# A change to a kernel

A Trainium2 kernel in Tile for eight cores. Each change is traced through the code before it is run; then its result is given, and at the end why.

## The reference

~~~python
import numpy as np
import jax
import jax.numpy as jnp
def _softmax(x, axis=-1):
    return jax.nn.softmax(x, axis=axis)
def _gelu(x):
    return jax.nn.gelu(x, approximate=True)
def _silu(x):
    return jax.nn.silu(x)
def _sigmoid(x):
    return jax.nn.sigmoid(x)
def _layernorm(x, axis=-1, eps=1e-05):
    m = jnp.mean(x, axis=axis, keepdims=True)
    v = jnp.var(x, axis=axis, keepdims=True)
    return (x - m) / jnp.sqrt(v + eps)
def _scatter_add(tgt, idx, src, axis=0):
    return tgt.at[idx].add(src)
def _segment_sum(src, seg, n):
    return jax.ops.segment_sum(src, seg, n)
kernel_name = 'mk_seq_preln_d1_jaxref_r8_dd4255'
def setup_float32(seed: int=0):
    np.random.seed(seed)
    _w = jnp.asarray
    def _L0_attn_setup():
        import jax, jax.numpy as jnp
        import numpy as np
        import math
        B_SZ, T, D_IN, D_OUT, N = (8, 512, 128, 128, 64)
        RMIN, RMAX, MAX_PHASE = (0.9, 1.0, 6.283)
        key = jax.random.key(0)
        ks = jax.random.split(key, 9)
        x = jax.random.normal(ks[0], (B_SZ, T, D_IN), dtype=jnp.float32)
        u1 = jax.random.uniform(ks[1], (N,), dtype=jnp.float32)
        u2 = jax.random.uniform(ks[2], (N,), dtype=jnp.float32)
        nu_log = jnp.log(-0.5 * jnp.log(u1 * (RMAX + RMIN) * (RMAX - RMIN) + RMIN ** 2))
        theta_log = jnp.log(MAX_PHASE * u2)
        lam_mod = jnp.exp(-jnp.exp(nu_log))
        gamma_log = jnp.log(jnp.sqrt(1.0 - jnp.square(lam_mod)))
        B_re = jax.random.normal(ks[3], (N, D_IN), dtype=jnp.float32) / math.sqrt(2 * D_IN)
        B_im = jax.random.normal(ks[4], (N, D_IN), dtype=jnp.float32) / math.sqrt(2 * D_IN)
        C_re = jax.random.normal(ks[5], (D_OUT, N), dtype=jnp.float32) / math.sqrt(N)
        C_im = jax.random.normal(ks[6], (D_OUT, N), dtype=jnp.float32) / math.sqrt(N)
        D = jax.random.normal(ks[7], (D_OUT, D_IN), dtype=jnp.float32) / math.sqrt(D_IN)
        return {'x': x, 'nu_log': nu_log, 'theta_log': theta_log, 'gamma_log': gamma_log, 'B_re': B_re, 'B_im': B_im, 'C_re': C_re, 'C_im': C_im, 'D': D}
    _L0_attn_in = _L0_attn_setup()
    def _L0_ffn_setup():
        import jax, jax.numpy as jnp
        import numpy as np
        B, T, C = (2, 64, 128)
        I = 512
        E = 8
        K = 2
        key = jax.random.key(0)
        ks = jax.random.split(key, 8)
        s = 0.02
        return {'x': jax.random.normal(ks[0], (B, T, C), jnp.float32), 'Wr1': jax.random.normal(ks[1], (C, C // 4), jnp.float32) * s, 'br1': jnp.zeros((C // 4,), jnp.float32), 'Wr2': jax.random.normal(ks[2], (C // 4, E), jnp.float32) * s, 'br2': jnp.zeros((E,), jnp.float32), 'Ws1': jax.random.normal(ks[3], (C, I), jnp.float32) * s, 'bs1': jnp.zeros((I,), jnp.float32), 'Ws2': jax.random.normal(ks[4], (I, C), jnp.float32) * s, 'bs2': jnp.zeros((C,), jnp.float32), 'We1': jax.random.normal(ks[5], (E, C, I), jnp.float32) * s, 'be1': jnp.zeros((E, I), jnp.float32), 'We2': jax.random.normal(ks[6], (E, I, C), jnp.float32) * s, 'be2': jnp.zeros((E, C), jnp.float32)}
    _L0_ffn_in = _L0_ffn_setup()
    _d = {'L0_attn_x': _L0_attn_in['x'], 'L0_attn_nu_log': _L0_attn_in['nu_log'], 'L0_attn_theta_log': _L0_attn_in['theta_log'], 'L0_attn_gamma_log': _L0_attn_in['gamma_log'], 'L0_attn_B_re': _L0_attn_in['B_re'], 'L0_attn_B_im': _L0_attn_in['B_im'], 'L0_attn_C_re': _L0_attn_in['C_re'], 'L0_attn_C_im': _L0_attn_in['C_im'], 'L0_attn_D': _L0_attn_in['D'], 'L0_ffn_Wr1': _L0_ffn_in['Wr1'], 'L0_ffn_br1': _L0_ffn_in['br1'], 'L0_ffn_Wr2': _L0_ffn_in['Wr2'], 'L0_ffn_br2': _L0_ffn_in['br2'], 'L0_ffn_Ws1': _L0_ffn_in['Ws1'], 'L0_ffn_bs1': _L0_ffn_in['bs1'], 'L0_ffn_Ws2': _L0_ffn_in['Ws2'], 'L0_ffn_bs2': _L0_ffn_in['bs2'], 'L0_ffn_We1': _L0_ffn_in['We1'], 'L0_ffn_be1': _L0_ffn_in['be1'], 'L0_ffn_We2': _L0_ffn_in['We2'], 'L0_ffn_be2': _L0_ffn_in['be2']}
    _x0 = _d['L0_attn_x']
    _d['L0_attn_x'] = jax.random.normal(jax.random.fold_in(jax.random.key(0), 1), (2, 1024, 128), dtype=_x0.dtype)
    del _x0
    return _d
def reference_float32(L0_attn_x, L0_attn_nu_log, L0_attn_theta_log, L0_attn_gamma_log, L0_attn_B_re, L0_attn_B_im, L0_attn_C_re, L0_attn_C_im, L0_attn_D, L0_ffn_Wr1, L0_ffn_br1, L0_ffn_Wr2, L0_ffn_br2, L0_ffn_Ws1, L0_ffn_bs1, L0_ffn_Ws2, L0_ffn_bs2, L0_ffn_We1, L0_ffn_be1, L0_ffn_We2, L0_ffn_be2):
    def _L0_attn_ref(x, nu_log, theta_log, gamma_log, B_re, B_im, C_re, C_im, D):
        import jax, jax.numpy as jnp
        import numpy as np
        import math
        B_SZ, T, D_IN, D_OUT, N = (8, 512, 128, 128, 64)
        RMIN, RMAX, MAX_PHASE = (0.9, 1.0, 6.283)
        lam = jnp.exp(-jnp.exp(nu_log) + 1j * jnp.exp(theta_log))
        gamma = jnp.exp(gamma_log)
        Bmat = B_re + 1j * B_im
        Bu = jnp.einsum('bti,ni->btn', x.astype(Bmat.dtype), Bmat) * gamma
        A = jnp.broadcast_to(lam, Bu.shape)
        def combine(e1, e2):
            a1, b1 = e1
            a2, b2 = e2
            return (a1 * a2, a2 * b1 + b2)
        _, states = jax.lax.associative_scan(combine, (A, Bu), axis=1)
        Cmat = C_re + 1j * C_im
        y = jnp.einsum('btn,on->bto', states, Cmat).real + jnp.einsum('bti,oi->bto', x, D)
        return y
    def _L0_ffn_ref(x, Wr1, br1, Wr2, br2, Ws1, bs1, Ws2, bs2, We1, be1, We2, be2):
        import jax, jax.numpy as jnp
        import numpy as np
        B, T, C = (2, 64, 128)
        I = 512
        E = 8
        K = 2
        Bb, Tt, Cc = x.shape
        xf = x.reshape(-1, Cc)
        logits = jax.nn.relu(xf @ Wr1 + br1) @ Wr2 + br2
        gates = jax.nn.softmax(logits, axis=-1)
        tg, ti = jax.lax.top_k(gates, K)
        tg = jax.nn.softmax(tg / K, axis=-1)
        out = jax.nn.silu(xf @ Ws1 + bs1) @ Ws2 + bs2
        for e in range(E):
            h = jax.nn.silu(xf @ We1[e] + be1[e]) @ We2[e] + be2[e]
            w = jnp.sum(tg * (ti == e), axis=-1)
            out = out + w[:, None] * h
        return out.reshape(Bb, Tt, Cc)
    x = L0_attn_x
    x = x + _L0_attn_ref(_layernorm(x, axis=-1), L0_attn_nu_log, L0_attn_theta_log, L0_attn_gamma_log, L0_attn_B_re, L0_attn_B_im, L0_attn_C_re, L0_attn_C_im, L0_attn_D)
    x = x + _L0_ffn_ref(_layernorm(x, axis=-1), L0_ffn_Wr1, L0_ffn_br1, L0_ffn_Wr2, L0_ffn_br2, L0_ffn_Ws1, L0_ffn_bs1, L0_ffn_Ws2, L0_ffn_bs2, L0_ffn_We1, L0_ffn_be1, L0_ffn_We2, L0_ffn_be2)
    return x
_drawn_inputs = setup_float32
def setup_float32(seed=0):
    import zlib
    import numpy as np
    out = dict(_drawn_inputs(seed))
    spreads = {'L0_ffn_br1': (0.0, 0.666),
     'L0_ffn_br2': (0.0, 0.1),
     'L0_ffn_bs1': (0.0, 0.566),
     'L0_ffn_bs2': (0.0, 0.1),
     'L0_ffn_be1': (0.0, 0.8),
     'L0_ffn_be2': (0.0, 0.1)}
    factors = {'L0_ffn_Wr1': 3.188}
    for name, (base, spread) in spreads.items():
        noise = np.random.default_rng([zlib.crc32(name.encode()), seed]).standard_normal(out[name].shape)
        drawn = base * np.exp(spread * noise) if base else spread * noise
        out[name] = jnp.asarray(drawn.astype(out[name].dtype))
    for name, factor in factors.items():
        out[name] = (out[name] * factor).astype(out[name].dtype)
    return out
def setup_inputs():
    return {k: jnp.asarray(v).astype(jnp.bfloat16) for k, v in setup_float32(0).items()}
def reference(**inputs):
    out = reference_float32(**{k: v.astype(jnp.float32) for k, v in inputs.items()})
    return jax.tree.map(lambda v: v.astype(jnp.bfloat16), out)
~~~

## The kernel

This version passes the check below.

~~~python
import math
import concourse.bass as bass
import concourse.tile as tile
from concourse import mybir
from concourse.libnrt import (
    PhysicalAddress,
    get_dma_mask_from_physical,
    logical_to_physical_core_id,
)
F32 = mybir.dt.float32
BF16 = mybir.dt.bfloat16
I32 = mybir.dt.int32
U32 = mybir.dt.uint32
AF = mybir.ActivationFunctionType
OP = mybir.AluOpType
ET = mybir.EngineType
N_ARMS = 512
CHUNK = 256
LN_EPS = 1e-5
def input_shard_spec():
    return {"L0_attn_x": ("core_a", ("core_b", "hbm"), None)}
def _phys(arm, rank):
    base = arm.logical - arm.logical % 8
    node = int(arm) // 128
    lg = base + rank
    return logical_to_physical_core_id(lg % 128, node & 1, trn_type="TRN2")
def _route(arm, rank):
    dst = PhysicalAddress.from_phys(_phys(arm, rank))
    mask = get_dma_mask_from_physical(arm.pa.phys % 128, dst.phys)
    return dst, mask
def _lowest(mask, n):
    out = 0
    for e in range(16):
        if mask >> e & 1 and n:
            out |= 1 << e
            n -= 1
    return out
def kernel(tc: tile.TileContext, ins: dict, outs: list) -> None:
    nc = tc.nc
    I = {k.replace("L0_attn_", "").replace("L0_ffn_", "f_"): v for k, v in ins.items()}
    out = outs[0]
    sb = tc.sbuf_pool(name="sb", bufs=1)
    ps = tc.psum_pool(name="ps", bufs=1)
    with sb as pool, ps as pp, nc.allow_low_precision(reason="bf16 activations"), \
            nc.allow_non_contiguous_dma(reason="small params"):
        _body(tc, nc, I, out, pool, pp)
def _body(tc, nc, I, out, pool, pp):
    groups = [list(range(8))]
    recv = pool.tile([128, 8, 2, 128], BF16, name="recv")
    gin = pool.tile([128, 3], BF16, name="gin")
    order = {ET.PE, ET.Activation, ET.DVE, ET.Pool, ET.SP}
    with tc.manual_schedule(engines=order):
        _work(tc, nc, I, out, pool, pp, recv, gin, groups)
def _work(tc, nc, I, out, pool, pp, recv, gin, groups):
    V, S, G, T, SP = nc.vector, nc.scalar, nc.gpsimd, nc.tensor, nc.sync
    E = 9
    def sbt(shape, dt, name):
        return pool.tile(shape, dt, name=name)
    def pst(shape, dt, tag):
        return pp.tile(shape, dt, name=tag, tag=tag, bufs={"A": 4, "B": 3, "D": 1}[tag])
    def spin(n):
        t = pst([128, 128], F32, "D")
        for _ in range(n):
            T.matmul(t[:], dz[:], dz[:], start=True, stop=True)
    lam = sbt([128, 3], BF16, "lam")
    x_sb = sbt([128, 2, 128], BF16, "x_sb")
    bcat = sbt([128, 128], BF16, "bcat")
    ccat = sbt([128, 128], BF16, "ccat")
    d_sb = sbt([128, 128], BF16, "d_sb")
    w1 = sbt([128, E, 512], BF16, "w1")
    w1t = sbt([128, E, 512], BF16, "w1t")
    w2 = sbt([128, E, 4, 128], BF16, "w2")
    wr1 = sbt([128, 32], BF16, "wr1")
    wr1t = sbt([128, 32], BF16, "wr1t")
    wr2 = sbt([33, 8], BF16, "wr2")
    b2 = sbt([E, 128], BF16, "b2")
    def dup(v):
        a = v[:]
        return bass.AP(a.tensor, a.offset, [[0, 2], [1, 64], [1, 1]])
    def row(v):
        return v[:].rearrange("(o i) -> o i", o=1)
    G.dma_start(out=bcat[64:128, :], in_=I["B_im"][:, :])
    SP.dma_start(out=x_sb[:], in_=I["x"][0].rearrange("(h p) f -> p h f", p=128))
    SP.dma_start(out=lam[:, 0:1], in_=dup(I["theta_log"]))
    SP.dma_start(out=bcat[0:64, :], in_=I["B_re"][:, :])
    SP.dma_start(out=lam[:, 1:2], in_=dup(I["nu_log"]))
    SP.dma_start(out=lam[:, 2:3], in_=dup(I["gamma_log"]))
    sched1 = (1, 2, 3, 0, 4, 5, 6, 7, 8)
    def load_w1(e, n=1):
        if e:
            SP.dma_start(out=w1[:, e:e + n, :], in_=I["f_We1"][e - 1:e - 1 + n].rearrange("e c i -> c e i"))
        else:
            SP.dma_start(out=w1[:, 0, :], in_=I["f_Ws1"][:, :])
    def load_w2(e, n=1):
        if e:
            SP.dma_start(out=w2[:, e:e + n],
                         in_=I["f_We2"][e - 1:e - 1 + n].rearrange("e (p b) c -> p e b c", b=4))
        else:
            SP.dma_start(out=w2[:, 0], in_=I["f_Ws2"].rearrange("(p b) c -> p b c", b=4))
    load_w1(1, 2)
    SP.dma_start(out=ccat[:, 0:64], in_=I["C_re"][:, :])
    SP.dma_start(out=ccat[:, 64:128], in_=I["C_im"][:, :])
    SP.dma_start(out=d_sb[:], in_=I["D"][:, :])
    load_w1(3, 2)
    load_w1(0)
    SP.dma_start(out=wr1[:], in_=I["f_Wr1"][:, :])
    SP.dma_start(out=wr1t[127:128, :], in_=row(I["f_br1"]))
    SP.dma_start(out=w1t[127:128, 1:9, :], in_=I["f_be1"][:, :].rearrange("(o e) i -> o e i", o=1))
    SP.dma_start(out=w1t[127:128, 0, :], in_=row(I["f_bs1"]))
    SP.dma_start(out=wr2[0:32, :], in_=I["f_Wr2"][:, :])
    SP.dma_start(out=wr2[32:33, :], in_=row(I["f_br2"]))
    load_w1(5, 2)
    load_w1(7, 2)
    load_w2(1, 2)
    load_w2(3, 2)
    load_w2(0)
    load_w2(5, 2)
    load_w2(7, 2)
    iq = sbt([128, 256], BF16, "iq")
    ident = iq[:, 0:128]
    proj = sbt([128, 128], BF16, "proj")
    cst = sbt([128, 8], F32, "cst")
    sg = sbt([128, 2], F32, "sg")
    zx = sbt([128, 256], BF16, "zx")
    r1 = sbt([33, 256], BF16, "r1")
    wgt = sbt([128, 2, 9], BF16, "wgt")
    stat = sbt([128, 2, 9], F32, "stat")
    stat2 = sbt([128, 2, 9], F32, "stat2")
    warm = sbt([128, 1], F32, "warm")
    dz = sbt([128, 128], BF16, "dz")
    V.memset(dz[:], 0.0)
    V.memset(cst[:, 0:1], math.pi / 2)
    S.activation(warm[:], cst[:, 0:1], AF.Silu)
    V.memset(iq[:], 0.0)
    V.memset(cst[:, 1:2], math.e)
    V.memset(cst[:, 2:3], math.exp(-1.0))
    V.memset(cst[:, 3:5], -0.5)
    V.memset(cst[:, 5:6], 256.0)
    V.memset(cst[:, 6:7], 0.0)
    V.memset(sg[:], -1.0)
    V.memset(sg[0:64, 0:1], 1.0)
    for st in (stat, stat2):
        V.memset(st[:, :, 6:9], 0.0)
        V.memset(st[:, :, 8:9], 128 * LN_EPS)
    V.memset(proj[:], 0.0)
    V.memset(gin[:], 0.0)
    V.memset(wgt[:], 1.0)
    V.memset(zx[:], 1.0)
    V.memset(r1[32:33, :], 1.0)
    def fill(dst, ncol, base, val):
        G.affine_select(out=dst, in_=dst, pattern=[[-1, ncol]], compare_op=OP.not_equal,
                        fill=val, base=base, channel_multiplier=1)
    tpos = sbt([128, 256], F32, "tpos")
    for arm in tc.SwitchCoreId([ET.Pool], n=N_ARMS):
        G.iota(tpos[:], pattern=[[1, 256]], base=CHUNK * (arm.logical % 4), channel_multiplier=0,
               allow_small_or_imprecise_dtypes=True)
    fill(ident, 128, 0, 1.0)
    fill(iq[:, 128:192], 64, -64, 1.0)
    fill(iq[:, 192:256], 64, 0, -1.0)
    fill(proj[:], 128, 0, 1.0)
    G.affine_select(out=proj[:], in_=proj[:], pattern=[[0, 128]], compare_op=OP.not_equal,
                    fill=-1.0, base=-127, channel_multiplier=1)
    tsc = sbt([128, 256], F32, "tsc")
    V.tensor_scalar(out=tsc[:], in0=tpos[:], scalar1=1.0 / (2 * math.pi), scalar2=None, op0=OP.mult)
    spin(32)
    par = sbt([128, 8], F32, "par")
    mv1 = sbt([128, 2, 2], F32, "mv1")
    rstd = sbt([128, 2], F32, "rstd")
    kint = sbt([128, 256], I32, "kint")
    frac = sbt([128, 2, 256], F32, "frac")
    cs = sbt([128, 2, 256], BF16, "cs")
    G.tensor_tensor(out=par[:, 0:1], in0=cst[:, 1:2], in1=lam[:, 0:1], op=OP.pow)
    for j in range(2):
        V.bn_stats(out=stat[:, j, 0:6], in_=x_sb[:, j])
    for j in range(2):
        V.bn_aggr(out=mv1[:, j], in_=stat[:, j])
    G.tensor_tensor(out=rstd[:], in0=mv1[:, :, 1], in1=cst[:, 3:5], op=OP.pow)
    xc = sbt([128, 2, 128], BF16, "xc")
    for j in range(2):
        V.tensor_scalar(out=xc[:, j], in0=x_sb[:, j], scalar1=mv1[:, j, 0:1], scalar2=None, op0=OP.subtract)
    V.tensor_scalar(out=kint[:], in0=tsc[:], scalar1=par[:, 0:1], scalar2=None, op0=OP.mult)
    V.scalar_tensor_tensor(out=frac[:, 1], in0=tsc[:], scalar=par[:, 0:1], in1=kint[:],
                           op0=OP.mult, op1=OP.subtract)
    G.tensor_tensor(out=par[:, 1:2], in0=cst[:, 1:2], in1=lam[:, 1:2], op=OP.pow)
    wT = pst([128, 256], F32, "B")
    T.matmul(wT[:], bcat[:], iq[:], start=True, stop=True)
    bu = sbt([128, 2, 128], BF16, "bu")
    G.tensor_tensor(out=par[:, 3:4], in0=cst[:, 2:3], in1=par[:, 1:2], op=OP.pow)
    xh = sbt([128, 2, 128], BF16, "xh")
    xT_ps = pst([128, 2, 128], BF16, "B")
    xT = sbt([128, 256], BF16, "xT")
    spin(2)
    S.copy(bu[:].rearrange("p k n -> p (k n)"), wT[:])
    for j in range(2):
        V.tensor_scalar(out=xh[:, j], in0=xc[:, j], scalar1=rstd[:, j:j + 1], scalar2=None, op0=OP.mult)
        T.transpose(xT_ps[:, j], xh[:, j], ident)
    S.activation(cs[:, 1], frac[:, 1], AF.Sin, scale=2 * math.pi)
    S.activation(frac[:, 0], frac[:, 1], AF.Abs)
    V.tensor_copy(out=xT[:], in_=xT_ps[:].rearrange("p h t -> p (h t)"))
    S.activation(cs[:, 0], frac[:, 0], AF.Sin, scale=-2 * math.pi, bias=cst[:, 0:1])
    uv = pst([128, 2, 256], F32, "A")
    spin(3)
    for k in (1, 0):
        T.matmul(uv[:, k], bu[:, k], xT[:], start=True, stop=True)
    enter = tc.collective(replica_groups=groups, shared_outs=[gin[:]], sems=1, alternate_barrier_sems=True)
    cc = enter.__enter__()
    G.tensor_tensor(out=par[:, 2:3], in0=cst[:, 1:2], in1=lam[:, 2:3], op=OP.pow)
    gam = sbt([128, 2], F32, "gam")
    G.tensor_tensor(out=gam[:], in0=sg[:], in1=par[:, 2:3].to_broadcast([128, 2]), op=OP.mult)
    G.tensor_tensor(out=par[:, 4:5], in0=par[:, 3:4], in1=cst[:, 5:6], op=OP.pow)
    iota8 = sbt([128, 2, 8], F32, "iota8")
    G.iota(iota8[:], pattern=[[0, 2], [1, 8]], base=0, channel_multiplier=0,
           allow_small_or_imprecise_dtypes=True)
    rf = sbt([128, 128], F32, "rf")
    rpow = sbt([128, 256], BF16, "rpow")
    V.tensor_tensor_scan(out=rf[:, 0:32], data0=par[:, 3:4].to_broadcast([128, 32]),
                         data1=cst[:, 6:7].to_broadcast([128, 32]),
                         initial=1.0, op0=OP.mult, op1=OP.add)
    for n in (32, 64):
        S.activation(rf[:, n:2 * n], rf[:, 0:n], AF.Copy, scale=rf[:, n - 1:n])
    S.copy(rpow[:, 0:128], rf[:])
    S.activation(rpow[:, 128:256], rf[:], AF.Copy, scale=rf[:, 127:128])
    csr = sbt([128, 2, 256], BF16, "csr")
    rot = sbt([128, 2, 256], BF16, "rot")
    for k in (1, 0):
        V.tensor_tensor(out=rot[:, k], in0=uv[:, k], in1=cs[:, k], op=OP.mult)
    win = sbt([128, 256], BF16, "win")
    V.tensor_tensor(out=win[:], in0=rot[:, 0], in1=rot[:, 1], op=OP.add)
    gs = sbt([128, 256], BF16, "gs")
    V.tensor_tensor_scan(out=gs[:], data0=par[:, 3:4].to_broadcast([128, 256]), data1=win[:],
                         initial=0.0, op0=OP.mult, op1=OP.add)
    for arm in tc.SwitchCoreId([ET.Pool], n=N_ARMS):
        rank = arm.logical % 8
        q = rank % 4
        if q == 3:
            cc.wait_entry_barrier(synchronizes=[gin[:]])
        for d in range(1, 4 - q):
            dst, mask = _route(arm, rank + d)
            cc.remote_dma(gin[:, 3 - d:4 - d], gs[:, 255:256], remote_sem=cc.sems[0],
                          pid=dst.pnc, routing_id=dst.rid, dma_engine_mask=_lowest(mask, 2))
        if q:
            cc.wait_inc(cc.sems[0], 2 * q, acquire=[gin[:]])
    enter.__exit__(None, None, None)
    def fold_mm(e):
        wp = pst([128, 512], F32, "A")
        T.matmul(wp[:], proj[:], w1[:, e], start=True, stop=True)
        return wp
    def fold(e, eng):
        wp = fold_mm(e)
        if eng is S:
            S.copy(w1t[0:127, e], wp[0:127])
        else:
            V.tensor_copy(out=w1t[0:127, e], in_=wp[0:127])
    cT = pst([128, 2, 128], BF16, "B")
    T.transpose(cT[:, 0], ccat[:], ident)
    T.transpose(cT[0:64, 1], ccat[:, 64:128], ident)
    T.transpose(cT[64:128, 1], ccat[:, 0:64], ident)
    dTp = pst([128, 128], BF16, "B")
    T.transpose(dTp[:], d_sb[:], ident)
    kc = sbt([128, 2, 128], BF16, "kc")
    for k in range(2):
        S.activation(kc[:, k], cT[:, k], AF.Copy, scale=gam[:, k:k + 1])
    dT = sbt([128, 128], BF16, "dT")
    S.copy(dT[:], dTp[:])
    fold(1, S)
    fold(2, S)
    fold(3, S)
    fold(4, S)
    spin(4)
    ypt = [pst([128, 128], F32, "B") for _ in range(2)]
    yp = [t[:] for t in ypt]
    pcs = sbt([128, 2, 256], BF16, "pcs")
    for k in range(2):
        V.tensor_tensor(out=pcs[:, k], in0=cs[:, k], in1=gs[:], op=OP.mult)
    for k in range(2):
        V.tensor_tensor(out=csr[:, k], in0=cs[:, k], in1=rpow[:], op=OP.mult)
    def toks(t, h):
        return t[:, h * 128:(h + 1) * 128]
    for j, y in enumerate(yp):
        T.matmul(y, ident, x_sb[:, j], start=True, stop=False)
        T.matmul(y, toks(xT[:], j), dT[:], start=False, stop=False)
        T.matmul(y, toks(pcs[:, 0], j), kc[:, 0], start=False, stop=False)
        T.matmul(y, toks(pcs[:, 1], j), kc[:, 1], start=False, stop=False)
    wr2h = sbt([33, 8], BF16, "wr2h")
    wrp = pst([128, 32], F32, "B")
    T.matmul(wrp[:], proj[:], wr1[:], start=True, stop=True)
    S.copy(wr1t[0:127, :], wrp[0:127, :])
    spin(6)
    g0 = sbt([128, 3], F32, "g0")
    V.tensor_tensor_scan(out=g0[:], data0=par[:, 4:5].to_broadcast([128, 3]), data1=gin[:],
                         initial=0.0, op0=OP.mult, op1=OP.add)
    kg = sbt([128, 2, 128], BF16, "kg")
    for k in range(2):
        V.tensor_scalar(out=kg[:, k], in0=kc[:, k], scalar1=g0[:, 2:3], scalar2=None, op0=OP.mult)
        for j, y in enumerate(yp):
            T.matmul(y, toks(csr[:, k], j), kg[:, k], start=False, stop=(k == 1))
    mv2 = sbt([128, 2, 2], F32, "mv2")
    rs2 = sbt([128, 2], F32, "rs2")
    yc = sbt([128, 2, 128], BF16, "yc")
    xn = sbt([128, 2, 128], BF16, "xn")
    acc = sbt([128, 2, 128], F32, "acc")
    for h in range(2):
        V.bn_stats(out=stat2[:, h, 0:6], in_=yp[h])
    for h in range(2):
        V.bn_aggr(out=mv2[:, h], in_=stat2[:, h])
    G.tensor_tensor(out=rs2[:], in0=mv2[:, :, 1], in1=cst[:, 3:5], op=OP.pow)
    G.dma_start(out=b2[0:8, :], in_=I["f_be2"][:, :])
    G.dma_start(out=b2[8:9, :], in_=row(I["f_bs2"]))
    ya = pst([128, 2, 128], F32, "B")
    for h in range(2):
        for a in range(2):
            o = ya[64 * a:64 * a + 64, h]
            pick = slice(128 * h + a, 128 * h + 128, 2)
            T.matmul(o, ident[:, a::2], x_sb[:, h], start=True, stop=False)
            T.matmul(o, xT[:, pick], dT[:], start=False, stop=False)
            for k in range(2):
                T.matmul(o, pcs[:, k, pick], kc[:, k], start=False, stop=False)
            for k in range(2):
                T.matmul(o, csr[:, k, pick], kg[:, k], start=False, stop=(k == 1))
    fold(0, S)
    fold(5, S)
    f6 = fold_mm(6)
    for h in range(2):
        V.tensor_scalar(out=yc[:, h], in0=yp[h], scalar1=mv2[:, h, 0:1], scalar2=None, op0=OP.subtract)
    V.tensor_scalar(out=wr2h[:], in0=wr2[:], scalar1=0.5, scalar2=None, op0=OP.mult)
    zp = [pst([128, 128], F32, t) for t in "DB"]
    perm = ident.rearrange("p (m a) -> p a m", a=2)
    V.tensor_scalar(out=xn[:, 0], in0=yc[:, 0], scalar1=rs2[:, 0:1], scalar2=None, op0=OP.mult)
    V.tensor_scalar(out=xn[:, 1], in0=yc[:, 1], scalar1=rs2[:, 1:2], scalar2=None, op0=OP.mult)
    for h in range(2):
        T.matmul(zp[h][:].rearrange("p (a m) -> p a m", a=2), xn[:, h], perm, start=True, stop=True)
    f7 = fold_mm(7)
    f8 = fold_mm(8)
    V.tensor_copy(out=zx[0:127, 0:128], in_=zp[0][0:127, :])
    S.copy(zx[0:127, 128:256], zp[1][0:127, :])
    S.copy(w1t[0:127, 6], f6[0:127])
    V.tensor_copy(out=w1t[0:127, 7], in_=f7[0:127])
    hss, hsh = {}, {}
    def up_mm(e, g):
        hp = pst([128, 2, 256], F32, "A")
        for k in range(2):
            T.matmul(hp[:, k], w1t[:, e, 2 * g + k::4], zx[:], start=True, stop=True)
        return hp
    def up(e, g):
        up_act(e, g, up_mm(e, g))
    def up_act(e, g, hp):
        hs = pool.tile([128, 2, 256], BF16, name="hs", tag="hs", bufs=12)
        S.activation(hs[:], hp[:], AF.Silu)
        hss[e, g] = hs
    def up_half(e, h):
        hp = pst([128, 4, 128], F32, "A")
        for b in range(4):
            T.matmul(hp[:, b], w1t[:, e, b::4], toks(zx[:], h), start=True, stop=True)
        hs = pool.tile([128, 4, 128], BF16, name="hs", tag="hs", bufs=12)
        S.activation(hs[:], hp[:], AF.Silu)
        hsh[e, h] = hs
    def down(e, h, o):
        for b in range(4):
            if (e, h) in hsh:
                hs = hsh[e, h][:, b]
            else:
                hs = toks(hss[e, b // 2][:, b % 2], h)
            T.matmul(o, hs, w2[:, e, b], start=(b == 0), stop=(b == 3 and e > 0))
    def down_half(e, h, tag):
        o = pst([128, 128], F32, tag)
        down(e, h, o[:])
        combine(e, h, o[:])
    w = sbt([128, 2, 8], F32, "w")
    res = [sbt([128, 128], BF16, f"res{h}") for h in range(2)]
    def combine(e, h, o):
        V.scalar_tensor_tensor(out=acc[:, h] if e < 8 else res[h][:], in0=o,
                               scalar=w[:, h, e - 1:e], in1=acc[:, h],
                               op0=OP.mult, op1=OP.add)
    rp = pst([32, 256], F32, "D")
    T.matmul(rp[:], wr1t[:], zx[:], start=True, stop=True)
    V.tensor_scalar(out=r1[0:32, :], in0=rp[:], scalar1=0.0, scalar2=None, op0=OP.max)
    V.tensor_copy(out=w1t[0:127, 8], in_=f8[0:127])
    V.tensor_copy(out=acc[:], in_=ya[:])
    up(1, 0)
    up(1, 1)
    u20 = up_mm(2, 0)
    lp = pst([128, 2, 8], F32, "D")
    for h in range(2):
        T.matmul(lp[:, h], r1[:, h * 128:(h + 1) * 128], wr2h[:], start=True, stop=True)
    rt = sbt([128, 2, 48], F32, "rt")
    m8, th, rc, eq0, eq1, sc = (rt[:, :, 8 * k:8 * k + 8] for k in range(6))
    idx = sbt([128, 2, 8], U32, "idx")
    idf = sbt([128, 2, 8], F32, "idf")
    wab = sbt([128, 2, 2, 8], F32, "wab")
    for h in range(2):
        V.max(out=m8[:, h], in_=lp[:, h])
    V.tensor_tensor(out=th, in0=m8[:, :, 0:1].to_broadcast([128, 2, 8]), in1=m8, op=OP.subtract)
    S.activation(th, th, AF.Tanh)
    up_act(2, 0, u20)
    for h in range(2):
        V.max_index(out=idx[:, h], in_max=m8[:, h], in_values=lp[:, h])
    V.tensor_copy(out=idf[:, :, 0:2], in_=idx[:, :, 0:2])
    for k, eq in enumerate((eq0, eq1)):
        V.tensor_tensor(out=eq, in0=iota8[:], in1=idf[:, :, k:k + 1].to_broadcast([128, 2, 8]),
                        op=OP.is_equal)
    V.tensor_scalar(out=th, in0=th, scalar1=1.0, scalar2=None, op0=OP.add)
    V.tensor_scalar(out=eq0, in0=eq0, scalar1=0.5, scalar2=None, op0=OP.mult)
    V.reciprocal(out=rc, in_=th)
    V.scalar_tensor_tensor(out=wab[:, 0], in0=eq1, scalar=0.5, in1=eq0, op0=OP.mult, op1=OP.add)
    V.tensor_reduce(out=sc[:, :, 0:1], in_=rc, axis=mybir.AxisListType.X, op=OP.add)
    V.scalar_tensor_tensor(out=wab[:, 1], in0=eq1, scalar=-0.5, in1=eq0, op0=OP.mult, op1=OP.add)
    V.tensor_scalar(out=sc[:, :, 1:2], in0=sc[:, :, 0:1], scalar1=-4.0, scalar2=16.0, op0=OP.mult, op1=OP.add)
    V.reciprocal(out=sc[:, :, 2:3], in_=sc[:, :, 1:2])
    V.scalar_tensor_tensor(out=sc[:, :, 3:4], in0=rc[:, :, 1:2], scalar=1.0, in1=sc[:, :, 2:3],
                           op0=OP.subtract, op1=OP.mult)
    obank = {}
    def down2(e):
        obank[e] = pst([128, 2, 128], F32, "B")
        for h in range(2):
            down(e, h, obank[e][:, h])
    def combine2(e):
        for h in range(2):
            combine(e, h, obank[e][:, h])
    up(2, 1)
    up(3, 0)
    up(3, 1)
    S.activation(sc[:, :, 4:5], sc[:, :, 3:4], AF.Tanh)
    for h in range(2):
        V.scalar_tensor_tensor(out=w[:, h], in0=wab[:, 1, h], scalar=sc[:, h, 4:5], in1=wab[:, 0, h],
                               op0=OP.mult, op1=OP.add)
    V.tensor_copy(out=wgt[:, :, 0:8], in_=w[:])
    down2(1)
    up(0, 0)
    up(0, 1)
    down2(2)
    combine2(1)
    up(4, 0)
    up(4, 1)
    down2(3)
    combine2(2)
    up(5, 0)
    up(5, 1)
    wts = sbt([9, 2, 128], BF16, "wts")
    wtp = pst([9, 2, 128], BF16, "D")
    for h in range(2):
        T.transpose(wtp[:, h], wgt[:, h, :], ident)
    V.tensor_copy(out=wts[:], in_=wtp[:])
    combine2(3)
    down2(4)
    combine2(4)
    up_half(6, 0)
    up_half(7, 0)
    o0 = pst([128, 2, 128], F32, "D")
    for h in range(2):
        down(0, h, o0[:, h])
        T.matmul(o0[:, h], wts[:, h], b2[:], start=False, stop=True)
    V.tensor_tensor(out=acc[:], in0=acc[:], in1=o0[:], op=OP.add)
    up_half(8, 0)
    up_half(6, 1)
    down_half(5, 0, "B")
    down_half(6, 0, "B")
    up_half(7, 1)
    down_half(5, 1, "B")
    down_half(7, 0, "B")
    up_half(8, 1)
    down_half(6, 1, "B")
    down_half(8, 0, "A")
    down_half(7, 1, "B")
    down_half(8, 1, "A")
    for h in range(1):
        G.memset(recv[:].rearrange("m r a c -> m (r a c)").bitcast(F32), 0.0)
    pieces = ((0, 0, 8), (1, 0, 6), (1, 6, 8))
    with tc.collective(replica_groups=groups, shared_outs=[recv[:]], sems=3, alternate_barrier_sems=True) as cc:
        for arm in tc.SwitchCoreId([ET.Pool], n=N_ARMS):
            if arm.logical % 8 == 0:
                for p, (h, lo, hi) in enumerate(pieces):
                    cc.wait_inc(cc.sems[p], (hi - lo) * 16, acquire=[recv[64 * h:64 * h + 64, lo:hi]])
        rows = out.rearrange("b (q h m a) c -> h m (b q) (a c)", q=4, h=2, a=2)
        for h, lo, hi in pieces:
            SP.dma_start(
                out=rows[h, :, lo:hi],
                in_=recv[64 * h:64 * h + 64, lo:hi].rearrange("m r a c -> m r (a c)"),
            )
        for arm in tc.SwitchCoreId([ET.Pool], n=N_ARMS):
            rank = arm.logical % 8
            dst, mask = _route(arm, 0)
            for p, (h, lo, hi) in enumerate(pieces):
                if lo <= rank < hi:
                    for a in range(2):
                        cc.remote_dma(recv[64 * h:64 * h + 64, rank, a, :], res[h][64 * a:64 * a + 64, :],
                                      remote_sem=cc.sems[p], pid=dst.pnc, routing_id=dst.rid,
                                      dma_engine_mask=_lowest(mask, 8))
~~~

## The check

Each version is built for the chip and then run in the instruction-level simulator with its race detector on. The run must end, and the outputs must be finite and agree with the reference within bounds. A version can fail by a data race, a semaphore race, a deadlock, NaN or inf, wrong values, a read of memory that it has not written, or a refusal by the build. The simulator fills memory that was never written with NaN and refuses most reads of bytes that still belong to an earlier tile. Tile gives a tile its slot at its first write; tiles of one tag take their slots in the order in which the code first writes them, while other ready work may be reordered; a deadlock over slots is found when the kernel is built.

## Change 1, to the kernel above

~~~diff
--- before.py
+++ after.py
@@ -71,9 +71,9 @@
     w1t = sbt([128, E, 512], BF16, "w1t")
     w2 = sbt([128, E, 4, 128], BF16, "w2")
     wr1 = sbt([128, 32], BF16, "wr1")
-    wr1t = sbt([128, 32], BF16, "wr1t")
-    wr2 = sbt([33, 8], BF16, "wr2")
-    b2 = sbt([E, 128], BF16, "b2")
+    wr1t = sbt([128, 128], BF16, "wr1t")
+    wr2 = sbt([128, 8], BF16, "wr2")
+    b2 = sbt([128, 128], BF16, "b2")
     def dup(v):
         a = v[:]
         return bass.AP(a.tensor, a.offset, [[0, 2], [1, 64], [1, 1]])
@@ -104,7 +104,7 @@
     load_w1(3, 2)
     load_w1(0)
     SP.dma_start(out=wr1[:], in_=I["f_Wr1"][:, :])
-    SP.dma_start(out=wr1t[127:128, :], in_=row(I["f_br1"]))
+    SP.dma_start(out=wr1t[127:128, 0:32], in_=row(I["f_br1"]))
     SP.dma_start(out=w1t[127:128, 1:9, :], in_=I["f_be1"][:, :].rearrange("(o e) i -> o e i", o=1))
     SP.dma_start(out=w1t[127:128, 0, :], in_=row(I["f_bs1"]))
     SP.dma_start(out=wr2[0:32, :], in_=I["f_Wr2"][:, :])
@@ -122,12 +122,14 @@
     cst = sbt([128, 8], F32, "cst")
     sg = sbt([128, 2], F32, "sg")
     zx = sbt([128, 256], BF16, "zx")
-    r1 = sbt([33, 256], BF16, "r1")
-    wgt = sbt([128, 2, 9], BF16, "wgt")
+    r1 = sbt([128, 256], BF16, "r1")
+    wgt = sbt([128, 2, 128], BF16, "wgt")
     stat = sbt([128, 2, 9], F32, "stat")
     stat2 = sbt([128, 2, 9], F32, "stat2")
     warm = sbt([128, 1], F32, "warm")
     dz = sbt([128, 128], BF16, "dz")
+    V.memset(wr1t[:], 0.0)
+    V.memset(wr2[:], 0.0)
     V.memset(dz[:], 0.0)
     V.memset(cst[:, 0:1], math.pi / 2)
     S.activation(warm[:], cst[:, 0:1], AF.Silu)
@@ -144,8 +146,11 @@
         V.memset(st[:, :, 8:9], 128 * LN_EPS)
     V.memset(proj[:], 0.0)
     V.memset(gin[:], 0.0)
-    V.memset(wgt[:], 1.0)
+    V.memset(b2[:], 0.0)
+    V.memset(wgt[:], 0.0)
+    V.memset(wgt[:, :, 8:9], 1.0)
     V.memset(zx[:], 1.0)
+    V.memset(r1[:], 0.0)
     V.memset(r1[32:33, :], 1.0)
     def fill(dst, ncol, base, val):
         G.affine_select(out=dst, in_=dst, pattern=[[-1, ncol]], compare_op=OP.not_equal,
@@ -281,10 +286,10 @@
         T.matmul(y, toks(xT[:], j), dT[:], start=False, stop=False)
         T.matmul(y, toks(pcs[:, 0], j), kc[:, 0], start=False, stop=False)
         T.matmul(y, toks(pcs[:, 1], j), kc[:, 1], start=False, stop=False)
-    wr2h = sbt([33, 8], BF16, "wr2h")
+    wr2h = sbt([128, 8], BF16, "wr2h")
     wrp = pst([128, 32], F32, "B")
     T.matmul(wrp[:], proj[:], wr1[:], start=True, stop=True)
-    S.copy(wr1t[0:127, :], wrp[0:127, :])
+    S.copy(wr1t[0:127, 0:32], wrp[0:127, :])
     spin(6)
     g0 = sbt([128, 3], F32, "g0")
     V.tensor_tensor_scan(out=g0[:], data0=par[:, 4:5].to_broadcast([128, 3]), data1=gin[:],
@@ -371,9 +376,9 @@
         V.scalar_tensor_tensor(out=acc[:, h] if e < 8 else res[h][:], in0=o,
                                scalar=w[:, h, e - 1:e], in1=acc[:, h],
                                op0=OP.mult, op1=OP.add)
-    rp = pst([32, 256], F32, "D")
+    rp = pst([128, 256], F32, "D")
     T.matmul(rp[:], wr1t[:], zx[:], start=True, stop=True)
-    V.tensor_scalar(out=r1[0:32, :], in0=rp[:], scalar1=0.0, scalar2=None, op0=OP.max)
+    V.tensor_scalar(out=r1[0:32, :], in0=rp[0:32, :], scalar1=0.0, scalar2=None, op0=OP.max)
     V.tensor_copy(out=w1t[0:127, 8], in_=f8[0:127])
     V.tensor_copy(out=acc[:], in_=ya[:])
     up(1, 0)
@@ -435,8 +440,8 @@
     combine2(2)
     up(5, 0)
     up(5, 1)
-    wts = sbt([9, 2, 128], BF16, "wts")
-    wtp = pst([9, 2, 128], BF16, "D")
+    wts = sbt([128, 2, 128], BF16, "wts")
+    wtp = pst([128, 2, 128], BF16, "D")
     for h in range(2):
         T.transpose(wtp[:, h], wgt[:, h, :], ident)
     V.tensor_copy(out=wts[:], in_=wtp[:])
~~~

### Trace

1. The diff, hunk by hunk.
 - `wr1t` goes from [128, 32] to [128, 128], `wr2` from [33, 8] to [128, 8], `b2` from [9, 128] to [128, 128].
 - The `br1` load now writes `wr1t[127:128, 0:32]`.
 - `r1` becomes [128, 256] and `wgt` [128, 2, 128]. `V.memset(wr1t[:], 0.0)` and `V.memset(wr2[:], 0.0)` are added before `V.memset(dz[:], 0.0)`.
 - Memsets are added for `b2` and `r1`. `wgt` is zeroed, then set to one in column 8.
 - `wr2h` becomes [128, 8]. The fold copy writes `wr1t[0:127, 0:32]`.
 - `rp` (tag "D") becomes [128, 256], and the ReLU reads `rp[0:32, :]`.
 - `wts` and `wtp` (tag "D") become [128, 2, 128].

2. Sizes. SBUF growth per partition is small: `wr1t` goes from 64 to 256 bytes, and `wgt` from 36 to 512. The others keep their bytes per partition, since the Trainium skill's SBUF page counts a tile's bytes along the free dimension. In PSUM, `rp` is 256 fp32 = 1024 bytes and `wtp` is 256 bf16 = 512 bytes, so each stays in one 2 KiB bank. Tags A, B and D still hold 4 + 3 + 1 = 8 banks. Space closes.

3. Matmul shapes. `T.matmul(rp[:], wr1t[:], zx[:])` has K = 128, M = 128, N = 256, and output [128, 256]; legal. The logits matmul takes `r1[:, h * 128:(h + 1) * 128]` as [128, 128] and `wr2h[:]` as [128, 8], giving `lp[:, h]` as [128, 8]; K agrees on both sides. The transpose of `wgt[:, h, :]`, [128, 128], goes to `wtp[:, h]`, [128, 128], both bf16. The bias matmul takes `wts[:, h]` [128, 128] and `b2[:]` [128, 128], giving [128, 128]. All are consistent.

4. Padding of `r1`. Are rows 33 to 127 written before the logits matmul reads them? `V.memset(r1[:], 0.0)` writes all 128 rows, `V.memset(r1[32:33, :], 1.0)` then sets the bias row, and the later ReLU writes rows 0 to 31. That order is right, and Tile orders the overlapping writes. The padding is finite zeros. Closed.

5. Padding of `b2` and `wgt`. `V.memset(b2[:], 0.0)` stands early. The loads `G.dma_start(out=b2[0:8, :], ...)` and `G.dma_start(out=b2[8:9, :], ...)` stand much later in the code, after `rs2`. Tile makes the loads wait for the memset, so rows 0 to 8 hold data and rows 9 to 127 hold zero. `wgt` is zeroed, column 8 becomes 1, and `V.tensor_copy(out=wgt[:, :, 0:8], in_=w[:])` fills 0 to 7. After the transpose, rows 9 to 127 of `wts` are zero, so the bias product is unchanged. Closed.

6. Is `wr2` handled in the same order as `b2`? In the code the loads come first:
 `SP.dma_start(out=wr2[0:32, :], in_=I["f_Wr2"][:, :])`
 `SP.dma_start(out=wr2[32:33, :], in_=row(I["f_br2"]))`
 After all weight loads come the scratch tiles, and only then `V.memset(wr2[:], 0.0)`. The memset covers rows 0 to 127, columns 0 to 7, so it covers both load targets. Tile records a write after write on the same bytes in traced order, so the memset on VectorE waits for the two DMAs to complete and then overwrites them. No later line loads `wr2` again. The only later use is `V.tensor_scalar(out=wr2h[:], in0=wr2[:], scalar1=0.5, ...)`, which therefore reads 128 rows of zero.

7. Could the memset run first, since it needs nothing from SP? Tile removes that freedom: the overlapping write is a dependency with a semaphore, and `manual_schedule` over the engines shows nothing that drops it. For the same reason it is no race. The opposite order would need the memset written before the loads, which the printed code does not do.

8. `wr1t` has the same shape of fault. `SP.dma_start(out=wr1t[127:128, 0:32], in_=row(I["f_br1"]))` comes earlier; `V.memset(wr1t[:], 0.0)` comes later and zeroes row 127 as well. `S.copy(wr1t[0:127, 0:32], wrp[0:127, :])` refills rows 0 to 126 only. The router's hidden bias, drawn with spread 0.666, is lost.

9. Does the new wait create a cycle? VectorE's memsets of `wr1t` and `wr2` now wait for the SP loads of the router parameters. The SP loads ahead of them, `x_sb`, `lam`, `bcat`, `w1`, `ccat`, `d_sb`, `wr1` and the `w1t` rows, write tiles with `bufs=1` at their first use and wait on no VectorE result. The SP queue therefore proceeds and the memsets are released. Later VectorE work starts later, which costs time only. No deadlock.

10. The numbers that follow. `wr2h` is all zero, so for h = 0 and h = 1 every logit in `lp` is exactly 0, for all 256 tokens of a core. `m8` is eight zeros; `th` = 0 - 0 = 0, Tanh gives 0, plus 1 gives 1, and `rc` = 1. The sum of eight is 8. Then 8 × -4 + 16 = -16, its reciprocal is -0.0625, and (1 - 1) × -0.0625 = 0. Tanh of 0 is 0, so `w` equals `wab[:, 0]`, half of each index match. No division by zero arises and everything is finite.

11. Which experts does that choose? `V.max_index` over eight equal values returns some result that depends on nothing in the token; the Trainium skill does not say how ties resolve. Whatever it is, every token gets the same expert pair (or one expert, or none) in place of its own top two.

12. Is the error large enough? In the reference each token's two experts carry weights near 0.5, because softmax is taken over gates divided by 2. An expert output is `silu(...) @ We2 + be2`. With hidden spread about 0.8, silu values run around 0.4 to 0.5 rms; over 512 terms of 0.02 that gives about 0.2, and `be2` adds 0.1. Swapping both experts at weight 0.5 moves most outputs by roughly 0.2, against a residual stream of order one or more. That is far above bf16 rounding. The check's bounds are not printed, so a very loose bound is the only way through.

13. Weighing. The certain fault on every schedule is `V.memset(wr2[:], 0.0)` after the `wr2` loads, which erases all router logits; the loss of `br1` in `wr1t` is the second and is masked by the first. No unwritten read, illegal operand, race or cycle was found in the widened shapes. The forecast is a run that ends with finite outputs whose expert routing is wrong.

Verdict before the run: it gives wrong values (chance of passing: 4 in 100).

### Result

The version gave wrong values.

~~~text
AssertionError: relative error 1.324633e-01 > 2e-2
assert 0.13246326552430476 < 0.02
~~~

## Trying a fix

Steps 6 and 8 found it: the late memsets of `wr2` and `wr1t` erase the loaded router weights and biases, which gives the relative error 1.324633e-01 against the bound 2e-2. Both memsets must precede the loads; `b2`, `r1` and `wgt` are already in that order.

~~~diff
--- before.py
+++ after.py
@@ -75,4 +75,6 @@
     wr2 = sbt([128, 8], BF16, "wr2")
     b2 = sbt([128, 128], BF16, "b2")
+    V.memset(wr1t[:], 0.0)
+    V.memset(wr2[:], 0.0)
     def dup(v):
         a = v[:]
@@ -129,6 +131,4 @@
     warm = sbt([128, 1], F32, "warm")
     dz = sbt([128, 128], BF16, "dz")
-    V.memset(wr1t[:], 0.0)
-    V.memset(wr2[:], 0.0)
     V.memset(dz[:], 0.0)
     V.memset(cst[:, 0:1], math.pi / 2)
~~~

The zeros now land first, and the three router loads into `wr1t` and `wr2` overwrite rows 127 and 0 to 32 afterwards. The SP queue gains a wait on two VectorE memsets that wait for nothing, so no cycle arises. Sizes and bank counts stay as they were. Padding rows and columns are still written before use. The remaining risk is a second value error hidden by the lost routing; the widened products recount correctly, so it is small. Chance of passing: 93 in 100.

The patched version passed the check.

The pass confirms that zeroing `wr1t` and `wr2` before their loads restores the values; the patched version was not run on a chip. It cures the fault and keeps the whole widening. The three router loads now wait for the memsets, where before the memsets waited for them, so the SP queue gives up its freedom from VectorE there. No run moved one memset alone, so neither move is proven separately.

## Why change 1 failed

The deciding rule is that Tile keeps overlapping writes in the order in which the code writes them, so the last writer's bytes stay. It comes from Tile's tracking of write after write. The unchanged kernel never memset these two tiles, which protected the loads. A chip would be harmed too, since the generated waits fix the same order there; not run.

The trace in hindsight. Step 6 decided it and holds: the `wr2` memset is traced after both loads, and nothing loads `wr2` again. Step 8 holds as well; the zero `wr2h` masked its fault, and the patched version has neither. Recounted, the -16 and -0.0625 of step 10 and the 8 banks of step 2 are right. Step 12 rested on an estimate because the bound was not printed; the message settles that doubt. How ties resolve in step 11 stays open, and the verdict did not need it.

To carry over. When a tile is widened and given a padding memset, check that the memset is written before every load or other write of data whose bytes it covers, since Tile keeps overlapping writes in the order of the code and a later full-tile memset erases the data. A memset that touches only bytes which no load writes may stand after the loads.
